# A change to a kernel

A Trainium2 kernel in raw Bass. Each change is traced through the code before it is run; then its result is given, and at the end why.

## The inputs

From the reference program:

~~~python
kernel_name = 'mk_prb_d1_jaxref_r8_3d9be5'
~~~

The reference program's inputs, by name, type and shape:

~~~text
L0_attn_x: float32 [16, 256, 128]
L0_attn_Wq: float32 [8, 8]
L0_attn_Wk: float32 [8, 8]
L0_attn_Wv: float32 [8, 8]
L0_ffn_gate_w: float32 [128, 16]
L0_ffn_gate_b: float32 [16]
L0_ffn_w1: float32 [16, 128, 176]
L0_ffn_b1: float32 [16, 176]
L0_ffn_w3: float32 [16, 128, 176]
L0_ffn_b3: float32 [16, 176]
L0_ffn_w2: float32 [16, 176, 128]
L0_ffn_b2: float32 [16, 128]
L0_ffn_sw1: float32 [128, 352]
L0_ffn_sb1: float32 [352]
L0_ffn_sw3: float32 [128, 352]
L0_ffn_sb3: float32 [352]
L0_ffn_sw2: float32 [352, 128]
L0_ffn_sb2: float32 [128]
~~~

## The kernel

This version passes the check below. Parts that the changes do not touch are left out, as marked.

~~~python
import concourse.bass as bass
from concourse import mybir
from contextlib import ExitStack
ALU = mybir.AluOpType
ACT = mybir.ActivationFunctionType
AX = mybir.AxisListType
F32 = mybir.dt.float32
F32R = mybir.dt.float32r
BF16 = mybir.dt.bfloat16
I32 = mybir.dt.int32
U32 = mybir.dt.uint32
P = 128
C, T = 16, 256
N = C * T
NT = N // P
GT = 4
NG = NT // GT
GW = GT * P
QT = 2 * GT
POOLED = (4, 5)
HT = NT // 2
H, D = 16, 8
NE, F = 16, 176
FH = F // 2
FP = 96
SP3 = 112
F2 = 2 * F
SF = 352
SCH = [(0, 128), (128, 128), (256, 96)]
NB = len(SCH)
NS = (2 * N + NE * (P - 1)) // P
UN = 20
FULL = 17
HELD = 4
BEHIND = 6
EHELD = 8
NP = (NS + 1) // 2
UP_BANK = (0, 2)
X_BANK, AT_BANK, DN_BANK = (2, 5, 5, 5, 5, 6), 7, 4
ROW = P + 16
TOK, CWT = P + 1, P + 2
RS = N // P + 1
ND = NS - 2 * N // P
NSL = NE * RS + ND
NZ = NE + ND
PB = 8
PP = P // PB
NZC = (NZ + PB - 1) // PB * PB
CL, NC = 2, NT // 2
YX = 8
DONE = (HT, HT + 8, HT + 12, HT + 14, NT)
LV = len(DONE) + 1
TAIL = tuple((c, 2) for c in range(0, C - 2, 2)) + ((C - 2, 1), (C - 1, 1))
LOOP_ADDS = (0, 1, 2, 3, 4)
TAIL_PE = 5
TAIL_DVE = (6, 7, 8)
ADD_AT = tuple(range(64, 84))
COVER = tuple((2 * t * P + NE * (P - 1)) // P for t in DONE)
FETCH = {67: (0,), 69: (1,), 71: (2,), 73: (3,)}
FINAL = {6: 3, 7: 4, 8: 5}
NW = 11
KEPT = 5
WP = P - 1
EARLY = ((2, 3), (5, 6))
EG = 7
G_BANK = (4, 7)
PACE_UP = {0: 4, 1: 5, 4: 6, 14: 8, 18: 9, 20: 10, 23: 11, 25: 12, 27: 13, 42: 16, 43: 17, 48: 18, 49: 19, 54: 20, 56: 21, 58: 22, 59: 23, 62: 24}
PACE_Y = {12: 1, 17: 2, 22: 3, 28: 4, 29: 5, 34: 6, 35: 7, 37: 8}
PACE_Z = {10: 1, 16: 2, 39: 4, 46: 5, 52: 6}
EPS = 1e-5
BIG = 3.0e38
WQ = NE * F2 // NW
NBIAS = NE * F2
K_ID, K_BLK, K_U, K_ONE = 0, 128, 256, 384
K_REV = 512
K_SLOT = K_REV + NE
K_EOFF = K_SLOT + 1
K_TOK = K_EOFF + NE
K_TOK2 = K_TOK + NT
K_PAD = K_TOK2 + NT
K_RND = K_PAD + NZC
K_STEP = K_RND + LV * NE
K_GW = K_STEP + LV * NE
K_GB = K_GW + NE
K_SB = K_GB + NE
K_HL = K_SB + 2 * NB
KW = K_HL + NE
WARM = 9
NY = 2 * N + NZ * P
class Chain:
    def __init__(self, eng, sem):
        self.eng, self.sem, self.base, self.n = eng, sem, 0, 0
    def did(self, ins):
        ins.then_inc(self.sem, 1)
        self.n += 1
    def sync(self, ins=None):
        if ins is not None:
            self.did(ins)
        self.eng.wait_ge(self.sem, self.base + self.n)
    def turn(self, start, it, per):
        self.base, self.n = start + it * per, 0
    def after(self, total):
        self.base, self.n = 0, total
def build(nc, d):
    ctx = ExitStack()
    with ctx:
        def sb(name, shape, dt=F32):
            return ctx.enter_context(nc.sbuf_tensor(name, shape, dt))
        def sem(name):
            return ctx.enter_context(nc.semaphore(name))
        xslot = nc.dram_tensor("xslot", (NSL * P, ROW), F32).ap()
        ydram = nc.dram_tensor("ydram", (NY, P), F32).ap()
        vdram = nc.dram_tensor("vdram", (1, C * P), F32).ap()
        bdram = nc.dram_tensor("bdram", (2, NBIAS), F32).ap()
        wdram = nc.dram_tensor("wdram", (1, NBIAS), F32).ap()
# ... lines 116 to 118 left out
        X = sb("X", [P, NT, P])
        XR = sb("XR", [P, NT, ROW])
# ... lines 121 to 170 left out
        sS = sb("sS", [P, 2, NB, GW])
# ... lines 172 to 174 left out
        def landing(c, w):
            flat, n = (XR[:].rearrange("p t r -> p (t r)"), c) if c < YX else (xnT, c - YX)
            return flat[:, n * 2 * CL * P:(n + w) * 2 * CL * P].rearrange("p (t k e) -> p t k e", k=2, e=P)
        RX = fw[:, 0:UN * ROW].rearrange("p (u r) -> p u r", r=ROW)
        prod_w = prod[:].rearrange("p b w -> p (b w)")
# ... lines 180 to 184 left out
        PS = ctx.enter_context(nc.psum_tensor("PS", [P, 8, 512], F32))
# ... lines 186 to 188 left out
        def over_e(col):
            return col.rearrange("p (t a) -> p t a", a=1).to_broadcast([P, HT, NE])
        l_x = [sem(f"l_x{g}") for g in range(NG)]
        l_kc, l_ws, l_sw, l_s2, l_w2, l_b = (sem(n) for n in ("l_kc", "l_ws", "l_sw", "l_s2", "l_w2", "l_b"))
        cd, ca, cp = sem("cd"), sem("ca"), sem("cp")
# ... lines 194 to 198 left out
        s_cum, s_tot, s_rk, s_em, s_idx, s_cw, s_pad, s_sl, s_slt = (
            sem(n) for n in ("s_cum", "s_tot", "s_rk", "s_em", "s_idx", "s_cw", "s_pad", "s_sl", "s_slt"))
        s_up, s_sg, s_si, s_sm, s_z, s_zc, s_zt, s_za = (sem(n) for n in ("s_up", "s_sg", "s_si", "s_sm", "s_z", "s_zc", "s_zt", "s_za"))
        s_at, s_ax = sem("s_at"), sem("s_ax")
        k_s1, k_r1 = (sem(n) for n in ("k_s1", "k_r1"))
        d_sc = [[[sem(f"d_sc{k}{h}{q}") for q in range(2)] for h in range(2)] for k in range(2)]
        d_rx = [sem(f"d_rx{u}") for u in range(UN // 2)]
        d_y = [sem(f"d_y{u}") for u in range(UN)]
        r_tp, r_xh, r_xl, r_up, r_sg, r_a, r_at, r_att, r_dn, r_y = (
            sem(n) for n in ("r_tp", "r_xh", "r_xl", "r_up", "r_sg", "r_a", "r_at", "r_att", "r_dn", "r_y"))
        d_yl = [sem(f"d_yl{i}") for i in range(len(TAIL))]
        d_o = sem("d_o")
        r_f, r_fs = sem("r_f"), sem("r_fs")
        s_fin, s_l1, s_l2 = sem("s_fin"), sem("s_l1"), sem("s_l2")
        s_land = sem("s_land")
        s_wh, s_wl = sem("s_wh"), sem("s_wl")
        l_wn, k_wn, d_wn, d_wb, d_wa = (sem(n) for n in ("l_wn", "k_wn", "d_wn", "d_wb", "d_wa"))
        s_f1, s_f2 = sem("s_f1"), sem("s_f2")
        s_alt, k_tok = sem("s_alt"), sem("k_tok")
        x_v = d["x"].rearrange("(c p b) e -> p c (b e)", p=P, b=CL)
        out_v = d["out"].rearrange("(c p b) e -> p c (b e)", p=P, b=CL)
        y_v = ydram[0:2 * N, :].rearrange("(p t k) e -> p t k e", t=NT, k=2)
        xs_v = xslot.rearrange("(s p) r -> s p r", p=P)
        def steps(run, between={}):
            for p in range(-1, NP + 2):
                if p in between:
                    between[p]()
                run(p)
        def has(p):
            return 0 <= p < NP
        def width(p):
            return min(2, NS - 2 * p)
        def ups(p, lo, hi):
            return PS[:, UP_BANK[p % 2]:UP_BANK[p % 2] + width(p), lo:hi]
        def x_bank(p):
            return PS[:, X_BANK[p if p < 4 else 4 + p % 2], 0:width(p) * P]
        def z_bank(g):
            return 5 if g < 2 else 4 if g < NG - 1 else 6
        block = ctx.enter_context(nc.Block(no_gpsimd_drain=True))
        @block.sync
        def _(sp):
            def load_x(g):
                sp.dma_start(X[:, g * GT:(g + 1) * GT, :].rearrange("p (c b) e -> p c (b e)", b=CL),
                             x_v[:, g * GT // CL:(g + 1) * GT // CL, :]).then_inc(l_x[g], 16)
            for g in range(2):
                load_x(g)
            sp.dma_start(wneg[:], d["w13"][WP:P, :].rearrange("a (p w) -> (a p) w", p=P)).then_inc(l_wn, 16)
            load_x(2)
            sp.dma_start(kc[:], d["kc"]).then_inc(l_kc, 16)
            load_x(3)
            sp.dma_start(sw13[:], d["sw13"]).then_inc(l_sw, 16)
            for g in range(4, NG):
                load_x(g)
            sp.dma_start(wbd[:].rearrange("p a b -> p (a b)"), d["wqk"]).then_inc(l_ws, 16)
            sp.dma_start(sw2[:, 0:2, :], d["sw2"][0:256, :].rearrange("(c p) n -> p c n", p=P)).then_inc(l_s2, 16)
            sp.dma_start(sw2[0:SP3, 2, :], d["sw2"][256:256 + SP3, :]).then_inc(l_s2, 16)
            sp.dma_start(braw[:], d["biases"]).then_inc(l_b, 16)
            sp.wait_ge(k_wn, 1)
            sp.dma_start(wdram.rearrange("a (p w) -> (a p) w", p=P), wneg[:]).then_inc(d_wn, 16)
            sp.wait_ge(k_fz, 2)
            fz_v = fz.rearrange("p (c w) -> p c w", w=PB * ROW)
            for q in range(NE, NZ, PB):
                n = min(PB, NZ - q)
                sp.dma_start(xs_v[NE * RS + q - NE:NE * RS + q - NE + n].rearrange("s (p b) r -> (s p) (b r)", b=PB),
                             fz_v[0:n * PP, q // PB, :]).then_inc(d_fill, 16)
            sp.wait_ge(d_wn, 16)
            sp.dma_start(w13, wdram.to_broadcast([P, NBIAS])).then_inc(d_wb, 16)
            sp.wait_ge(k_bl, 1)
            for k, part in enumerate((bhi, blo)):
                sp.dma_start(bdram[k].rearrange("(p w) -> p w", p=P), part[:].bitcast(F32)).then_inc(d_bst, 16)
            sp.wait_ge(s_vs, 1)
# ... lines 270 to 288 left out
            def scattered(h):
                for k in range(2):
                    for q in range(2):
                        sp.wait_ge(d_sc[k][h][q], 16 * QT)
            held = [sp.alloc_register(f"slot{v}") for v in range(HELD)]
            def load(j, u, used):
                if j % HELD == 0:
                    n = min(HELD, NS - j)
                    sp.reg_load(held[0:n], emi[1:2, j:j + n])
                if used is not None:
                    sp.wait_ge(d_y[u], 16 * used)
                sl = sp.snap(held[j % HELD], min_val=0, max_val=NSL - 1)
                sp.dma_start(RX[:, u, :], xs_v[bass.ds(sl, 1)].rearrange("s p r -> p (s r)")).then_inc(d_rx[u // 2], 16)
# ... lines 302 to 310 left out
            def fetch(i):
                c, w = TAIL[i]
                sp.dma_start(landing(c, w), y_v[:, c * CL:(c + w) * CL, :, :]).then_inc(d_yl[i], 16)
# ... lines 314 to 324 left out
            def store_added(i):
                c, w = TAIL[i]
                sp.wait_ge(s_l2, 2 * LOOP_ADDS.index(i) + 2)
                sp.dma_start(out_v[:, c:c + w, :],
                             X[:, c * CL:(c + w) * CL, :].rearrange("p (c b) e -> p c (b e)", b=CL)).then_inc(d_o, 16)
# ... lines 330 to 345 left out
        def _(pool):
            ch = Chain(pool, cp)
            def landed(j):
                pool.wait_ge(d_y[j % UN], 16 * (j // UN + 1))
                pool.sem_inc(s_land, 1)
# ... lines 351 to 363 left out
                             kc[:, K_PAD:K_PAD + NZC].bitcast(I32).rearrange("p (s a) -> p s a", a=1)).then_inc(k_fz, 1)
            ch.did(pool.tensor_copy(XR[:, :, TOK:TOK + 1].bitcast(I32),
                                    kc[:, K_TOK:K_TOK + NT].bitcast(I32).rearrange("p (s a) -> p s a", a=1)))
            pool.tensor_copy(alt[:, :, 0:1].bitcast(I32),
                             kc[:, K_TOK2:K_TOK2 + NT].bitcast(I32).rearrange("p (s a) -> p s a", a=1)).then_inc(k_tok, 1)
            pool.wait_ge(l_ws, 16)
            pool.tensor_tensor(wbd[:], wbd[:], kc[:, K_BLK:K_BLK + P].rearrange("p (a b) -> p a b", a=1)
                               .to_broadcast([P, 3, P]), ALU.mult).then_inc(k_wbd, 1)
            for g in POOLED:
                pool.wait_ge(s_rs, g // 2 + 1)
                for t in range(g * GT, (g + 1) * GT):
                    ins = pool.tensor_scalar(XR[:, t, 0:P], X[:, t, :], mv[:, t, 0:1], rstd[:, t:t + 1],
                                             ALU.subtract, ALU.mult)
                ins.then_inc(s_xp, 1)
            pool.wait_ge(d_wb, 16)
            pool.dma_start(w13, d["w13"], accum_op=ALU.add, max_dma_last_dim=NBIAS).then_inc(d_wa, 16)
            ch.sync()
            n = 0
            for h in range(2):
                for k in range(2):
                    pool.wait_ge(s_idx, 2 * h + k + 1)
                    pool.wait_ge(s_cw, 2 * h + k + 1)
                    for q in range(2):
                        part = slice(h * HT + q * QT, h * HT + (q + 1) * QT)
                        if k == 1:
                            pool.wait_ge(s_alt, 2 * (2 * h + q) + 2)
                        for t in range(part.start, part.stop):
                            if n in PACE_UP:
                                pool.wait_ge(s_up, PACE_UP[n])
                            if n in PACE_Y:
                                pool.wait_ge(s_y, PACE_Y[n])
                            if n in PACE_Z:
                                pool.wait_ge(s_z, PACE_Z[n])
                            pool.indirect_dma_start(xslot, bass.IndirectOffsetOnAxis(ap=idx[:, k, t:t + 1], axis=0),
                                                    XR[:, t, :], None).then_inc(d_sc[k][h][q], 16)
                            n += 1
            for p in range(NP):
                pool.wait_ge(r_y, p + 1)
                for j in range(2 * p, 2 * p + width(p)):
                    v = j % UN
                    if j >= BEHIND:
                        landed(j - BEHIND)
                    pool.indirect_dma_start(ydram, bass.IndirectOffsetOnAxis(ap=RX[:, v, TOK:TOK + 1].bitcast(I32), axis=0),
                                            yb[:, v, :], None).then_inc(d_y[v], 16)
            for j in range(NS - BEHIND, NS):
                landed(j)
        @block.vector
        def _(dve):
            ch = Chain(dve, cd)
            def stats(g):
                dve.wait_ge(l_x[g], 16)
                for t in range(g * GT, (g + 1) * GT):
                    ins = dve.bn_stats(st[:, t, :], X[:, t, :])
                ch.sync(ins)
                for t in range(g * GT, (g + 1) * GT):
                    ins = dve.bn_aggr(mv[:, t, :], st[:, t, :])
                ins.then_inc(s_var, 1)
            def invert(q):
                dve.wait_ge(s_std, q + 1)
                v = rstd[:, q * QT:(q + 1) * QT]
                dve.reciprocal(v, v).then_inc(s_rs, 1)
            def norm(g):
                dve.wait_ge(s_rs, g // 2 + 1)
                for t in range(g * GT, (g + 1) * GT):
                    ins = dve.tensor_scalar(XR[:, t, 0:P], X[:, t, :], mv[:, t, 0:1], rstd[:, t:t + 1],
                                            ALU.subtract, ALU.mult)
                ins.then_inc(s_xn, 1)
            def half(h):
                return slice(h * HT, (h + 1) * HT)
            def flat(v, h):
                return v[:, half(h)].rearrange("p t e -> p (t e)")
            def first(h):
                v = half(h)
                at = PS[:, G_BANK[h], 0:HT * NE].rearrange("p (t e) -> p t e", e=NE)
                dve.wait_ge(s_gl, (h + 1) * NG // 2)
                ch.sync(dve.tensor_reduce(sm[:, MX, v], at, AX.X, ALU.max))
                dve.tensor_tensor(lg[:, v], at, over_e(sm[:, MX, v]), ALU.subtract).then_inc(s_dl, 1)
# ... lines 441 to 447 left out
            def second(h):
                v = half(h)
                dve.tensor_reduce(sm[:, MX2, v], lg2[:, v], AX.X, ALU.max).then_inc(s_m2, 1)
                dve.wait_ge(s_m2, h + 1)
                ch.sync(dve.tensor_tensor(eq[:, v], lg2[:, v], over_e(sm[:, MX2, v]), ALU.is_equal))
                ch.sync(dve.tensor_tensor(eq[:, v], eq[:, v], rev_b, ALU.mult))
            def third(h):
                v = half(h)
                ch.sync(dve.tensor_reduce(sm[:, R2, v], eq[:, v], AX.X, ALU.max))
                ch.sync(dve.tensor_tensor(m2[:, v], over_e(sm[:, R2, v]), rev_b, ALU.is_equal))
                ch.sync(dve.tensor_tensor(mbf[:, h], m1[:, v].rearrange("p t e -> p e t"),
                                          m2[:, v].rearrange("p t e -> p e t"), ALU.add))
            def weigh(h):
                v = half(h)
                dve.wait_ge(s_exg, 2 * h + 2)
                ch.sync(dve.tensor_reduce(sm[:, SUM, v], ex[:, v], AX.X, ALU.add))
                dve.reciprocal(XR[:, v, CWT:CWT + 1], sm[:, SUM, v].rearrange("p (t a) -> p t a", a=1)).then_inc(s_cw, 1)
                dve.wait_ge(s_cw, 2 * h + 1)
                dve.tensor_tensor(alt[:, v, 1:2], sm[:, CW2, v].rearrange("p (t a) -> p t a", a=1),
                                  XR[:, v, CWT:CWT + 1], ALU.mult).then_inc(s_cw, 1)
            def rank(h):
                dve.wait_ge(k_keep, 1)
                dve.tensor_tensor_scan(cum[:, h].rearrange("p e t -> p (e t)"), keep.rearrange("p e t -> p (e t)"),
                                       mbf[:, h].rearrange("p e t -> p (e t)"), 0.0, ALU.mult, ALU.add).then_inc(s_cum, 1)
            def index(k, h):
                v = half(h)
                m, r = ((m1, R1), (m2, R2))[k]
                dve.wait_ge(s_rk, h + 1)
                if k:
                    dve.wait_ge(s_idx, 2 * h + k)
                ch.sync(dve.tensor_tensor(eq[:, v], PS[:, 4, h * HT * NE:(h + 1) * HT * NE].rearrange("p (e t) -> p t e", e=NE),
                                          m[:, v], ALU.mult))
                dve.tensor_reduce(idx[:, k, v], eq[:, v], AX.X, ALU.max).then_inc(s_idx, 1)
# ... lines 481 to 509 left out
            dve.tensor_tensor(blo[:], braw[:], bhi[:].bitcast(F32), ALU.subtract).then_inc(k_bl, 1)
            def slot_table():
                level, ends, left = (se[:, k, :] for k in range(3))
                lv, lf, size = (v.rearrange("p (k e) -> p k e", e=NE) for v in (level, left, sz[:]))
                slot_no = kc[0:NS, K_SLOT:K_SLOT + 1]
                dve.wait_ge(s_tot, 1)
                dve.tensor_tensor(padr[:], PS[0:1, 4, (LV - 1) * NE:LV * NE], kc[0:1, K_EOFF:K_EOFF + NE], ALU.add).then_inc(s_pad, 1)
                ch.sync(dve.tensor_tensor(ntl[:], PS[:, 4, 0:LV * NE], kc[:, K_RND:K_RND + LV * NE], ALU.add))
                ch.sync(dve.tensor_scalar(ntl[:], ntl[:], 7, None, ALU.arith_shift_right))
                ch.sync(dve.tensor_copy(level, ntl[:]))
                ch.did(dve.tensor_copy(size[:, 0, :], lv[:, 0, :]))
                ch.did(dve.tensor_tensor(size[:, 1:LV, :], lv[:, 1:LV, :], lv[:, 0:LV - 1, :], ALU.subtract))
                ch.sync(dve.tensor_scalar(left, level, -1.0, float(RS), ALU.mult, ALU.add))
                ch.did(dve.tensor_tensor(lf[:, 1:LV, 0:NE - 1], lf[:, 1:LV, 0:NE - 1], lv[:, 0:LV - 1, 1:NE], ALU.add))
                ch.did(dve.scalar_tensor_tensor(out=lf[:, 0:LV - 1, NE - 1], in0=lv[:, 0:LV - 1, 0], scalar=-float(NE * RS),
                                                in1=lf[:, 0:LV - 1, NE - 1], op0=ALU.add, op1=ALU.add))
                ch.sync(dve.tensor_tensor_scan(ends, kc[:, K_ONE:K_ONE + LV * NE], sz[:], 0.0, ALU.mult, ALU.add))
                ch.sync(dve.tensor_tensor(ge[:, 2, :], slot_no.to_broadcast([NS, LV * NE]), ends[0:NS], ALU.is_ge))
                ch.did(dve.tensor_tensor(ge[:, 0, :], ge[:, 2, :], kc[0:NS, K_STEP:K_STEP + LV * NE], ALU.mult))
                ch.sync(dve.tensor_tensor(ge[:, 1, :], ge[:, 2, :], left[0:NS], ALU.mult))
                ch.sync(dve.tensor_reduce(slf[:], ge[:, 0:2, :], AX.X, ALU.add))
                ch.sync(dve.tensor_scalar(slf[:, 0:1], slf[:, 0:1], float(NE - 1), float(F2), ALU.min, ALU.mult))
                dve.tensor_tensor(slf[:, 1:2], slf[:, 1:2], slot_no, ALU.add).then_inc(s_sl, 1)
            def final_waits():
                reach = se[0:1, 1, :].rearrange("p (k e) -> p k e", e=NE)[:, LV - len(FINAL):LV, NE - 1:NE]
                dve.tensor_scalar(fin[:].rearrange("p (k j) -> p k j", j=1), reach, 1.0, None, ALU.max).then_inc(s_fin, 1)
            def second_place(h, q):
                v = slice(h * HT + q * QT, h * HT + (q + 1) * QT)
                dve.wait_ge(k_tok, 1)
                dve.wait_ge(d_sc[0][h][q], 16 * QT)
                dve.tensor_copy(XR[:, v, TOK:TOK + 1].bitcast(I32), alt[:, v, 0:1].bitcast(I32)).then_inc(s_alt, 1)
                dve.wait_ge(s_cw, 2 * h + 2)
                dve.tensor_copy(XR[:, v, CWT:CWT + 1], alt[:, v, 1:2]).then_inc(s_alt, 1)
            def slots():
                dve.wait_ge(s_slt, 1)
                dve.tensor_copy(emi[:], PS[0:2, 4, LV * NE:LV * NE + NS]).then_inc(s_em, 1)
            def gated(g, b):
                for c, (_, m) in enumerate(SCH):
                    dve.wait_ge(s_si, g * NB + c + 1)
                    for w in (slice(0, GW // 2), slice(GW // 2, GW)):
                        ins = dve.tensor_tensor(sS[0:m, b, c, w], sS[0:m, b, c, w], sG[0:m, b, c, w], ALU.mult)
                    ins.then_inc(s_sm, 1)
            def gated_up(g, c):
                m, k, b = SCH[c][1], (c + g) % 2, g % 2
                dve.wait_ge(s_sg, g * NB + c + 2 * NB + 1)
                dve.scalar_tensor_tensor(out=sS[0:m, b, c, :], in0=PS[0:m, 2 + k, :], scalar=sbc[0:m, c, 1:2],
                                         in1=sS[0:m, b, c, :], op0=ALU.add, op1=ALU.mult).then_inc(s_sm, 1)
            def add_z(g):
                dve.wait_ge(s_zt, g + 1)
                v = X[:, g * GT:(g + 1) * GT, :].rearrange("p t e -> p (t e)")
                dve.tensor_tensor(v, PS[:, z_bank(g), :], v, ALU.add).then_inc(s_za, 1)
            def attend_product(g, k):
                c = g * 2 + k
                prv = pr[:, c, :].rearrange("p (b h) -> p b h", b=2).rearrange(
                    "p b (h a) -> p b h a", a=1).to_broadcast([P, 2, H, D])
                vbv = Vb[:, c:c + 1, :].rearrange("p a (h e) -> p a h e", h=H).to_broadcast([P, 2, H, D])
                return dve.tensor_tensor(ap[:, k, :].rearrange("p (b h e) -> p b h e", b=2, h=H), prv, vbv, ALU.mult)
            def attend_part(n):
                c = n // 2
                if n % 2 == 0:
                    if c >= 2:
                        dve.wait_ge(s_ax, c - 1)
                    attend_product(c // 2, c % 2).then_inc(s_at, 1)
                else:
                    dve.wait_ge(s_at, c + 1)
                    dve.wait_ge(s_za, c // 2 + 1)
                    v = X[:, c * CL:(c + 1) * CL, :].rearrange("p t e -> p (t e)")
                    dve.tensor_tensor(v, ap[:, c % 2, :], v, ALU.add).then_inc(s_ax, 1)
            def score(g):
                dve.wait_ge(s_y, g + 1)
                if g >= 2:
                    ch.sync()
                dve.tensor_tensor(prod[:, g % 2, :].rearrange("p (t e) -> p t e", t=GT),
                                  PS[:, 6 + g % 2, :].rearrange("p (t e) -> p t e", t=GT),
                                  XR[:, g * GT:(g + 1) * GT, 0:P], ALU.mult).then_inc(s_pr, 1)
            def tally(g):
                dve.wait_ge(s_pr, g + 1)
                ch.did(dve.tensor_reduce(sc[:, g * GT * H:(g + 1) * GT * H],
                                         prod[:, g % 2, :].rearrange("p (r d) -> p r d", d=D), AX.X, ALU.add))
            def split(q):
                dve.wait_ge(s_wh, q + 1)
                for at in (q * WQ, q * WQ + WQ // 2):
                    cols = slice(at, at + WQ // 2)
                    ins = dve.tensor_tensor(w13l[0:WP, cols], w13[0:WP, cols], w13h[0:WP, cols].bitcast(F32), ALU.subtract)
                ins.then_inc(s_wl, 1)
            def shift_scores():
                ch.sync()
                sc_v = sc[:].rearrange("p (c r) -> p c r", c=C)
                ch.sync(dve.tensor_reduce(mxa[:], sc_v.rearrange("p c r -> p r c"), AX.X, ALU.max))
                dve.tensor_tensor(sd[:], sc_v, mxa[:].rearrange("p (a r) -> p a r", a=1).to_broadcast([P, C, 2 * H]),
                                  ALU.subtract).then_inc(s_ds, 1)
            def shares():
                dve.wait_ge(s_exa, 1)
                ch.sync(dve.tensor_reduce(mxa[:], pr.rearrange("p c r -> p r c"), AX.X, ALU.add))
                ch.sync(dve.reciprocal(mxa[:], mxa[:]))
                ch.sync(dve.tensor_tensor(pr, pr,
                                          mxa[:].rearrange("p (a r) -> p a r", a=1).to_broadcast([P, C, 2 * H]), ALU.mult))
                dve.wait_ge(d_vb, 16)
            gated(0, 0)
            first(1)
            second(1)
            gated(1, 1)
            add_z(0)
            weigh(1)
            gated_up(2, 0)
            third(1)
            gated_up(2, 1)
            rank(1)
            add_z(1)
            score(0)
            second_place(0, 0)
            index(0, 1)
            index(1, 1)
            tally(0)
            gated_up(2, 2)
            split(0)
            gated_up(3, 0)
            score(1)
            tally(1)
            gated_up(3, 1)
            split(1)
            score(2)
            slot_table()
            second_place(0, 1)
            gated_up(3, 2)
            split(2)
            score(3)
            slots()
            final_waits()
            tally(2)
            score(4)
            tally(3)
            tally(4)
            split(3)
            add_z(2)
            gated_up(4, 0)
            gated_up(4, 1)
            score(5)
            score(6)
            tally(5)
            gated_up(4, 2)
            tally(6)
            score(7)
            tally(7)
            shift_scores()
            split(4)
            add_z(3)
            shares()
            gated_up(5, 0)
            gated_up(5, 1)
            split(5)
            add_z(4)
            gated_up(5, 2)
            split(6)
            gated_up(6, 0)
            split(7)
            gated_up(6, 1)
            second_place(1, 0)
            gated_up(6, 2)
            split(8)
            add_z(5)
            gated_up(7, 0)
            gated_up(7, 1)
            split(9)
            gated_up(7, 2)
            split(10)
            dve.wait_ge(s_wl, NW)
            def low(p):
                q, w = 2 * (p % 2), width(p)
                dve.wait_ge(r_xh, p + 1)
                dve.tensor_tensor(rxl[:, q:q + w, :].rearrange("p b e -> p (b e)"), x_bank(p),
                                  rxh[:, q:q + w, :].rearrange("p b e -> p (b e)").bitcast(F32), ALU.subtract).then_inc(r_xl, 1)
            def run(p):
                if has(p):
                    q, w = 2 * (p % 2), width(p)
                    dve.wait_ge(r_sg, p + 1)
                    dve.tensor_tensor(ra[:, q:q + w, :], sg[:, q:q + w, :], ups(p, F, F2), ALU.mult).then_inc(r_a, 1)
                if has(p + 2):
                    low(p + 2)
                if has(p - 2):
                    w, v = width(p - 2), 2 * (p - 2) % UN
                    dve.wait_ge(r_dn, p - 1)
                    dve.tensor_tensor(yb[:, v:v + w, :], PS[:, DN_BANK, 0:w * P].rearrange("p (b e) -> p b e", e=P),
                                      RX[:, v:v + w, CWT:CWT + 1].to_broadcast([P, w, P]), ALU.mult).then_inc(r_y, 1)
            def dense_six():
                add_z(6)
            def add_rows(n):
                i, b, k = LOOP_ADDS[n // 4], n // 2 % 2, n % 2
                c, w = TAIL[i]
                o = X[:, (c + b) * CL:(c + b + 1) * CL, :]
                rows = landing(c, w)[:, b * CL:(b + 1) * CL, k, :]
                if k:
                    dve.wait_ge(s_l1, n // 2 + 1)
                else:
                    dve.wait_ge(d_yl[i], 16)
                dve.tensor_tensor(o, rows, o, ALU.add).then_inc(s_l2 if k else s_l1, 1)
            low(0)
            for p in range(-1, NP + 2):
                if p == 0:
                    dve.wait_ge(s_z, NG - 1)
                if p == 1:
                    second_place(1, 1)
                    dense_six()
                    dve.wait_ge(s_z, NG)
                    dve.memset(turned[64:96], 1.0).then_inc(k_r1, 1)
                if p == 2:
                    add_z(7)
                run(p)
                if 2 <= p < 2 + C:
                    attend_part(2 * p - 4)
                    attend_part(2 * p - 3)
                for n, at in enumerate(ADD_AT):
                    if at // 2 == p:
                        add_rows(n)
            for n, i in enumerate(TAIL_DVE):
                c, w = TAIL[i]
                o = X[:, c * CL:(c + w) * CL, :]
                dve.wait_ge(d_yl[i], 16)
                dve.tensor_tensor(o, landing(c, w)[:, :, 0, :], o, ALU.add).then_inc(s_f1, 1)
                dve.wait_ge(s_f1, n + 1)
                dve.tensor_tensor(o, o, landing(c, w)[:, :, 1, :], ALU.add).then_inc(s_f2, 1)
        @block.scalar
        def _(act):
            def early(n):
                g, c = n // NB, n % NB
                m = SCH[c][1]
                act.wait_ge(s_up, n + 1)
                act.activation(sS[0:m, g, c, :], PS[0:m, EARLY[n % 2][0], :], ACT.Identity, bias=sbc[0:m, c, 0:1]).then_inc(s_sg, 1)
                act.activation(sG[0:m, g, c, :], PS[0:m, EARLY[n % 2][1], :], ACT.Identity, bias=sbc[0:m, c, 1:2]).then_inc(s_sg, 1)
            def silus(g):
                for c, (_, m) in enumerate(SCH):
                    act.wait_ge(s_sg, 2 * (g * NB + c) + 2)
                    act.activation(sS[0:m, g, c, :], sS[0:m, g, c, :], ACT.Silu).then_inc(s_si, 1)
            def shifted_exp(h):
                act.wait_ge(s_dl, h + 1)
                v = slice(h * HT, (h + 1) * HT)
                act.activation(ex[:, v, :].rearrange("p t e -> p (t e)"), lg[:, v, :].rearrange("p t e -> p (t e)"), ACT.Exp).then_inc(s_exg, 1)
            def deviation(q):
                act.wait_ge(s_var, 2 * q + 2)
                act.activation(rstd[:, q * QT:(q + 1) * QT], mv[:, q * QT:(q + 1) * QT, 1], ACT.Sqrt,
                               bias=eps[:, 0:1]).then_inc(s_std, 1)
            def copies(g):
                act.wait_ge(s_tp, g + 1)
                for k in range(2):
                    act.activation(xnT[:, g * GW + k * T:g * GW + (k + 1) * T], PS[:, g % 2, k * T:(k + 1) * T],
                                   ACT.Copy, accum_out=xsum[:, 2 * g + k:2 * g + k + 1]).then_inc(s_xt, 1)
            def second_exp(h):
                act.wait_ge(s_m2, h + 1)
                act.activation(sm[:, CW2, h * HT:(h + 1) * HT], sm[:, MX2, h * HT:(h + 1) * HT], ACT.Exp).then_inc(s_exg, 1)
            def gates(g, c):
                m, b = SCH[c][1], g % 2
                k = (c + g) % 2
                act.wait_ge(s_up, g * NB + c + 1)
                act.activation(sS[0:m, b, c, :], PS[0:m, k, :], ACT.Silu, bias=sbc[0:m, c, 0:1]).then_inc(s_sg, 1)
            def z_copy(g):
                act.wait_ge(s_z, g + 1)
                act.activation(zT[:, g % 2, :], PS[:, z_bank(g), :], ACT.Copy).then_inc(s_zc, 1)
            def high(q):
                if q == 0:
                    act.wait_ge(d_wa, 16)
                cols = slice(q * WQ, (q + 1) * WQ)
                act.activation(w13h[0:WP, cols], w13[0:WP, cols], ACT.Copy).then_inc(s_wh, 1)
# ... lines 772 to 780 left out
            copies(3)
            deviation(2)
            early(1)
            deviation(3)
            shifted_exp(0)
            early(2)
            early(3)
            second_exp(0)
            copies(4)
            early(4)
            copies(5)
            act.wait_ge(l_b, 16)
            act.activation(bhi[:], braw[:], ACT.Copy).then_inc(k_bh, 1)
            silus(0)
            copies(6)
            copies(7)
            early(5)
            act.wait_ge(k_mbd, 1)
            act.activation(mbd[:], PS[:, 0, 0:P], ACT.Copy).then_inc(k_mbd, 1)
            act.wait_ge(s_v, 1)
            act.activation(vS[:], PS[0:C, 1, 0:P], ACT.Copy).then_inc(s_vs, 1)
            silus(1)
            shifted_exp(1)
            second_exp(1)
            z_copy(0)
            gates(2, 0)
            gates(2, 1)
            z_copy(1)
            gates(2, 2)
            gates(3, 0)
            high(0)
            gates(3, 1)
            high(1)
            gates(3, 2)
            high(2)
            high(3)
            z_copy(2)
            gates(4, 0)
            gates(4, 1)
            gates(4, 2)
            high(4)
            act.wait_ge(s_ds, 1)
            act.activation(pr.rearrange("p c r -> p (c r)"), sd[:].rearrange("p c r -> p (c r)"), ACT.Exp,
                           scale=float(P) ** -0.5).then_inc(s_exa, 1)
            z_copy(3)
            gates(5, 0)
            gates(5, 1)
            high(5)
            z_copy(4)
            gates(5, 2)
            gates(6, 0)
            high(6)
            high(7)
            z_copy(5)
            gates(6, 1)
            gates(6, 2)
            high(8)
            gates(7, 0)
            gates(7, 1)
            high(9)
            gates(7, 2)
            high(10)
            def upper(p):
                q, w = 2 * (p % 2), width(p)
                act.wait_ge(r_tp, p + 1)
                act.activation(rxh[:, q:q + w, :].rearrange("p b e -> p (b e)"), x_bank(p), ACT.Copy).then_inc(r_xh, 1)
            def run(p):
                if has(p):
                    q, w = 2 * (p % 2), width(p)
                    act.wait_ge(r_up, p + 1)
                    act.activation(sg[:, q:q + w, :], ups(p, 0, F), ACT.Silu).then_inc(r_sg, 1)
                if has(p + 2):
                    upper(p + 2)
                if has(p - 1):
                    b, w = (p - 1) % 2, width(p - 1)
                    act.wait_ge(r_at, p)
                    if p == 1:
                        act.wait_ge(k_r1, 1)
                    act.activation(raT[0:FH, b, 0:2 * w * P], PS[0:FH, AT_BANK, 0:2 * w * P], ACT.Copy).then_inc(r_att, 1)
            upper(0)
            steps(run, {0: lambda: z_copy(6), 1: lambda: z_copy(7)})
            c, w = TAIL[TAIL_PE]
            act.wait_ge(r_f, 1)
            act.activation(X[:, c * CL:(c + w) * CL, :].rearrange("p t e -> p (t e)"), PS[:, 0, :], ACT.Copy).then_inc(r_fs, 1)
            act.wait_ge(r_fs, 1)
            act.dma_start(out_v[:, c:c + w, :],
                          X[:, c * CL:(c + w) * CL, :].rearrange("p (c b) e -> p c (b e)", b=CL)).then_inc(d_o, 16)
            c, w = TAIL[TAIL_DVE[0]]
            act.wait_ge(s_f2, 1)
            act.dma_start(out_v[:, c:c + w, :],
                          X[:, c * CL:(c + w) * CL, :].rearrange("p (c b) e -> p c (b e)", b=CL)).then_inc(d_o, 16)
        @block.tensor
        def _(pe):
            def turn(g):
                if g in POOLED:
                    pe.wait_ge(s_xp, POOLED.index(g) + 1)
                else:
                    pe.wait_ge(s_xn, g + 1 - sum(o < g for o in POOLED))
                if g >= 2:
                    pe.wait_ge(s_xt, 2 * g - 2)
                for t in range(GT):
                    ins = pe.transpose(PS[:, g % 2, t * P:(t + 1) * P], XR[:, g * GT + t, 0:P], ident)
                ins.then_inc(s_tp, 1)
            def bias(h):
                pe.matmul(PS[:, G_BANK[h], 0:HT * NE].rearrange("p (t e) -> p t e", e=NE), kc[0:1, K_ONE:K_ONE + P],
                          gb.rearrange("p (a e) -> p a e", a=1).to_broadcast([1, HT, NE]), start=True, stop=False)
            def logits(g):
                pe.wait_ge(s_xt, 2 * g + 2)
                for t in range(g * GT, (g + 1) * GT):
                    k = t % HT
                    ins = pe.matmul(PS[:, G_BANK[t // HT], k * NE:(k + 1) * NE], xnT[:, t * P:(t + 1) * P], gw, start=False, stop=(k == HT - 1))
                ins.then_inc(s_gl, 1)
            def rank(h):
                at = PS[:, 4, h * HT * NE:(h + 1) * HT * NE].rearrange("p (e t) -> p e t", e=NE)
                pe.wait_ge(k_bf, 1)
                pe.wait_ge(s_cum, h + 1)
                pe.matmul(at, lbf[:], mbf[:, h], start=True, stop=False)
                pe.matmul(at, obf[0:2, :], eob[:].rearrange("p (e a) -> p e a", a=1).to_broadcast([2, NE, HT]), start=False, stop=False)
                if h:
                    pe.matmul(at, obf[:], cum[:, 0, :, HT - 1:HT].to_broadcast([P, NE, HT]), start=False, stop=False)
                pe.matmul(at, obf[:], cum[:, h], start=False, stop=True).then_inc(s_rk, 1)
            def project(g):
                if g >= 2:
                    pe.wait_ge(s_pr, g - 1)
                for t in range(GT):
                    tile = g * GT + t
                    ins = pe.matmul(PS[:, 6 + g % 2, t * P:(t + 1) * P], xnT[:, tile * P:(tile + 1) * P], mbd[:],
                                    start=True, stop=True)
                ins.then_inc(s_y, 1)
            def up(g, c):
                f, m = SCH[c]
                k = (c + g) % 2
                if g == 2 and c < 2:
                    pe.wait_ge(s_sg, 4 * NB - 2)
                else:
                    pe.wait_ge(s_sm, g * NB + c - 1)
                xv = xnT[:, g * GW:(g + 1) * GW]
                pe.matmul(PS[0:m, k, :], sw1[:, f:f + m], xv, start=True, stop=True)
                pe.matmul(PS[0:m, 2 + k, :], sw3[:, f:f + m], xv, start=True, stop=True).then_inc(s_up, 1)
            def early(n):
                f, m = SCH[n % NB]
                if n >= 2:
                    pe.wait_ge(s_sg, 2 * n - 2)
                xv = xnT[:, (n // NB) * GW:(n // NB + 1) * GW]
                pe.matmul(PS[0:m, EARLY[n % 2][0], :], sw1[:, f:f + m], xv, start=True, stop=True)
                pe.matmul(PS[0:m, EARLY[n % 2][1], :], sw3[:, f:f + m], xv, start=True, stop=True).then_inc(s_up, 1)
            def down(g):
                b = g % 2
                pe.wait_ge(s_sm, g * NB + NB)
                if g == 2:
                    pe.wait_ge(s_em, 1)
                elif g and g < NG - 1:
                    pe.wait_ge(s_za, g)
                for c, (_, m) in enumerate(SCH):
                    k = m + (c == NB - 1)
                    ins = pe.matmul(PS[:, z_bank(g), :], sw2[0:k, c, :], sS[0:k, b, c, :], start=(c == 0), stop=(c == NB - 1))
                ins.then_inc(s_z, 1)
            def back(g):
                pe.wait_ge(s_zc, g + 1)
                for t in range(GT):
                    ins = pe.transpose(PS[:, z_bank(g), t * P:(t + 1) * P], zT[:, g % 2, t * P:(t + 1) * P], ident)
                ins.then_inc(s_zt, 1)
            pe.wait_ge(k_warm, 2)
            for _ in range(WARM):
                pe.matmul(PS[:, 3, 0:2 * P], prod[:, 0, 0:P], prod[:, 0, 0:2 * P], start=True, stop=True)
            pe.wait_ge(l_kc, 16)
            turn(0)
            bias(0)
            turn(1)
            logits(0)
            logits(1)
            pe.wait_ge(l_sw, 16)
            early(0)
            turn(2)
            turn(3)
            early(1)
            logits(2)
            logits(3)
            early(2)
            early(3)
            turn(4)
            early(4)
            bias(1)
            logits(4)
            turn(5)
            rank(0)
            early(5)
            logits(5)
            turn(6)
            turn(7)
            logits(6)
            logits(7)
            pe.wait_ge(k_wbd, 1)
            pe.wait_ge(s_xt, 2 * NG)
            pe.matmul(PS[:, 0, 0:P], wbd[:, 0, :], wbd[:, 1, :], start=True, stop=True).then_inc(k_mbd, 1)
            pe.matmul(PS[0:C, 1, 0:P], xsum[:], wbd[:, 2, :], start=True, stop=True).then_inc(s_v, 1)
            pe.wait_ge(s_sg, 4 * NB)
            pe.wait_ge(k_s1, 1)
            pe.wait_ge(l_s2, 32)
            down(0)
            pe.wait_ge(k_mbd, 2)
            up(2, 0)
            back(0)
            project(0)
            pe.wait_ge(s_vs, 1)
            up(2, 1)
            down(1)
            pe.wait_ge(s_dl, 2)
            project(1)
            up(2, 2)
            back(1)
            rank(1)
            up(3, 0)
            pe.wait_ge(s_idx, 4)
            for k in range(LV):
                at = PS[:, 4, k * NE:(k + 1) * NE]
                ins = pe.matmul(at, obf[:], cum[:, 0, :, HT - 1], start=True, stop=(k < 2))
                if k >= 2:
                    ins = pe.matmul(at, obf[:], cum[:, 1, :, DONE[k - 1] - HT - 1], start=False, stop=True)
            ins.then_inc(s_tot, 1)
            project(2)
            up(3, 1)
            up(3, 2)
            up(4, 0)
            project(3)
            pe.wait_ge(s_sl, 1)
            pe.matmul(PS[0:2, 4, LV * NE:LV * NE + NS], slf[:], ident[0:NS, 0:NS], start=True, stop=True).then_inc(s_slt, 1)
            project(4)
            up(4, 1)
            down(2)
            project(5)
            project(6)
            back(2)
            up(4, 2)
            project(7)
            down(3)
            up(5, 0)
            back(3)
            up(5, 1)
            down(4)
            up(5, 2)
            back(4)
            up(6, 0)
            down(5)
            up(6, 1)
            back(5)
            up(6, 2)
            up(7, 0)
            up(7, 1)
            up(7, 2)
            pe.wait_ge(s_sm, NG * NB - 1)
            held = [pe.alloc_register(f"expert{v}") for v in range(EHELD)]
            def read_experts(p):
                v, n = 2 * p % EHELD, min(4, NS - 2 * p)
                pe.reg_load(held[v:v + n], emi[0:1, 2 * p:2 * p + n])
            value = {}
            def expert(j):
                value[j] = pe.snap(held[j % EHELD], min_val=0, max_val=(NE - 1) * F2)
                return value[j]
            def turn_rows(p):
                if 2 <= p <= 4:
                    pe.wait_ge(r_xl, p)
                v = 2 * p
                pe.wait_ge(d_rx[v % UN // 2], 32 * (v // UN) + 16 * width(p))
                for i in range(width(p)):
                    j = v + i
                    ins = pe.transpose(x_bank(p)[:, i * P:(i + 1) * P], RX[:, j % UN, 1:P + 1], ident)
                ins.then_inc(r_tp, 1)
            def run(p):
                if has(p):
                    q = 2 * (p % 2)
                    if p == 0:
                        pe.wait_ge(s_wl, NW)
                        pe.wait_ge(s_sm, NG * NB)
                        pe.wait_ge(d_bup, 32)
                        pe.wait_ge(l_w2, 16)
# ... lines 1057 to 1067 left out
                if has(p - 1):
                    q = 2 * ((p - 1) % 2)
                    pe.wait_ge(r_a, p)
                    if p == 1:
                        pe.wait_ge(s_pr, NG)
                    else:
                        pe.wait_ge(r_att, p - 1)
                    for i in range(width(p - 1)):
# ... lines 1076 to 1079 left out
                if has(p - 2):
# ... lines 1081 to 1083 left out
                    if p == 2:
                        pe.wait_ge(s_za, NG)
                    if p > 2:
                        pe.wait_ge(r_y, p - 2)
# ... lines 1088 to 1095 left out
            def last_two():
                down(7)
                back(6)
            turn_rows(0)
            steps(run, {0: lambda: down(6), 1: last_two, 2: lambda: back(7)})
            pe.wait_ge(r_a, NP)
            c, w = TAIL[TAIL_PE]
# ... lines 1103 to 1107 left out
def constants():
# ... lines 1109 to 1127 left out
    k[:, K_STEP + NE - 1:K_STEP + (LV - 1) * NE:NE] = 1 - NE
    return k
def arrays_of(inp):
    import numpy as np
# ... lines 1132 to 1148 left out
    r = {
        "x": a["L0_attn_x"].reshape(N, P),
        "kc": kc,
        "wqk": np.concatenate([np.tile(a["L0_attn_Wq"], (H, H)), np.tile(a["L0_attn_Wk"], (H, H)),
                               np.tile(a["L0_attn_Wv"].T, (H, H))], axis=1),
# ... lines 1154 to 1157 left out
    }
    return {n: np.ascontiguousarray(v) for n, v in r.items()}
def program(nc, arrays):
    d = {n: nc.dram_tensor(f"in_{n}", v.shape, mybir.dt.from_np(v.dtype), kind="ExternalInput").ap()
         for n, v in arrays.items()}
    d["out"] = nc.dram_tensor("out_0", (N, P), F32, kind="ExternalOutput").ap()
    build(nc, d)
def kernel(**inputs):
    import concourse.bacc as bacc
    from concourse.bass_utils import run_bass_kernel_spmd
    arrays = arrays_of(inputs)
    nc = bacc.Bacc("TRN2", target_bir_lowering=False, num_devices=1)
    program(nc, arrays)
    r = run_bass_kernel_spmd(nc, [{f"in_{n}": v for n, v in arrays.items()}], core_ids=[0])
    return r.results[0]["out_0"].reshape(C, T, P)
~~~

## The check

Each version is built for the chip and then run in the instruction-level simulator with its race detector on. The run must end, and the outputs must be finite and agree with the reference within bounds. A version can fail by a data race, a semaphore race, a deadlock, NaN or inf, wrong values, a read of memory that it has not written, or a refusal by the build. The simulator fills memory that was never written with NaN and refuses most reads of bytes that still belong to an earlier tile.

## Change 1, to the kernel above

~~~diff
--- before.py
+++ after.py
@@ -64,9 +64,10 @@
 EARLY = ((2, 3), (5, 6))
 EG = 7
 G_BANK = (4, 7)
-PACE_UP = {0: 4, 1: 5, 4: 6, 14: 8, 18: 9, 20: 10, 23: 11, 25: 12, 27: 13, 42: 16, 43: 17, 48: 18, 49: 19, 54: 20, 56: 21, 58: 22, 59: 23, 62: 24}
-PACE_Y = {12: 1, 17: 2, 22: 3, 28: 4, 29: 5, 34: 6, 35: 7, 37: 8}
-PACE_Z = {10: 1, 16: 2, 39: 4, 46: 5, 52: 6}
+PACE_UP = {0: 5, 2: 6, 14: 8, 18: 9, 21: 10, 24: 11, 25: 12, 31: 14, 37: 15, 41: 16, 44: 17, 49: 19}
+PACE_Y = {13: 1, 17: 2, 22: 3, 27: 4, 30: 5, 34: 7, 38: 8}
+PACE_Z = {11: 1, 16: 2, 33: 3, 40: 4, 46: 5, 51: 6}
+PACE_T = {12: 1, 19: 2, 35: 3, 43: 4, 48: 5}
 EPS = 1e-5
 BIG = 3.0e38
 WQ = NE * F2 // NW
@@ -394,6 +395,8 @@
                                 pool.wait_ge(s_y, PACE_Y[n])
                             if n in PACE_Z:
                                 pool.wait_ge(s_z, PACE_Z[n])
+                            if n in PACE_T:
+                                pool.wait_ge(s_zt, PACE_T[n])
                             pool.indirect_dma_start(xslot, bass.IndirectOffsetOnAxis(ap=idx[:, k, t:t + 1], axis=0),
                                                     XR[:, t, :], None).then_inc(d_sc[k][h][q], 16)
                             n += 1
@@ -615,60 +618,61 @@
             third(1)
             gated_up(2, 1)
             rank(1)
+            second_place(0, 0)
             add_z(1)
             score(0)
-            second_place(0, 0)
             index(0, 1)
             index(1, 1)
             tally(0)
             gated_up(2, 2)
-            split(0)
             gated_up(3, 0)
             score(1)
             tally(1)
             gated_up(3, 1)
-            split(1)
             score(2)
+            gated_up(3, 2)
+            second_place(0, 1)
             slot_table()
-            second_place(0, 1)
-            gated_up(3, 2)
-            split(2)
-            score(3)
             slots()
             final_waits()
+            score(3)
             tally(2)
             score(4)
-            tally(3)
-            tally(4)
-            split(3)
-            add_z(2)
             gated_up(4, 0)
             gated_up(4, 1)
+            tally(3)
             score(5)
+            add_z(2)
+            tally(4)
             score(6)
+            gated_up(4, 2)
             tally(5)
-            gated_up(4, 2)
+            split(0)
+            score(7)
             tally(6)
-            score(7)
+            gated_up(5, 0)
             tally(7)
+            add_z(3)
             shift_scores()
-            split(4)
-            add_z(3)
-            shares()
-            gated_up(5, 0)
+            split(1)
             gated_up(5, 1)
-            split(5)
+            split(2)
+            second_place(1, 0)
+            split(3)
             add_z(4)
             gated_up(5, 2)
+            split(4)
+            shares()
+            gated_up(6, 0)
+            split(5)
+            gated_up(6, 1)
             split(6)
-            gated_up(6, 0)
+            gated_up(6, 2)
             split(7)
-            gated_up(6, 1)
-            second_place(1, 0)
-            gated_up(6, 2)
-            split(8)
+            second_place(1, 1)
             add_z(5)
             gated_up(7, 0)
+            split(8)
             gated_up(7, 1)
             split(9)
             gated_up(7, 2)
@@ -708,7 +712,6 @@
                 if p == 0:
                     dve.wait_ge(s_z, NG - 1)
                 if p == 1:
-                    second_place(1, 1)
                     dense_six()
                     dve.wait_ge(s_z, NG)
                     dve.memset(turned[64:96], 1.0).then_inc(k_r1, 1)
@@ -813,20 +816,20 @@
             high(1)
             gates(3, 2)
             high(2)
+            gates(4, 0)
             high(3)
+            gates(4, 1)
             z_copy(2)
-            gates(4, 0)
-            gates(4, 1)
+            high(4)
             gates(4, 2)
-            high(4)
+            z_copy(3)
+            gates(5, 0)
+            gates(5, 1)
+            z_copy(4)
             act.wait_ge(s_ds, 1)
             act.activation(pr.rearrange("p c r -> p (c r)"), sd[:].rearrange("p c r -> p (c r)"), ACT.Exp,
                            scale=float(P) ** -0.5).then_inc(s_exa, 1)
-            z_copy(3)
-            gates(5, 0)
-            gates(5, 1)
             high(5)
-            z_copy(4)
             gates(5, 2)
             gates(6, 0)
             high(6)
@@ -991,6 +994,7 @@
             back(1)
             rank(1)
             up(3, 0)
+            project(2)
             pe.wait_ge(s_idx, 4)
             for k in range(LV):
                 at = PS[:, 4, k * NE:(k + 1) * NE]
@@ -998,15 +1002,14 @@
                 if k >= 2:
                     ins = pe.matmul(at, obf[:], cum[:, 1, :, DONE[k - 1] - HT - 1], start=False, stop=True)
             ins.then_inc(s_tot, 1)
-            project(2)
             up(3, 1)
             up(3, 2)
             up(4, 0)
             project(3)
+            project(4)
+            up(4, 1)
             pe.wait_ge(s_sl, 1)
             pe.matmul(PS[0:2, 4, LV * NE:LV * NE + NS], slf[:], ident[0:NS, 0:NS], start=True, stop=True).then_inc(s_slt, 1)
-            project(4)
-            up(4, 1)
             down(2)
             project(5)
             project(6)
~~~

### Trace

1. Hunks in order.
 - PACE_UP, PACE_Y and PACE_Z get new values, and PACE_T is new; they hold back the Pool scatters `n` = 0..63 on `s_up`, `s_y`, `s_z`, `s_zt`.
 - Pool gains `pool.wait_ge(s_zt, PACE_T[n])`.
 - DVE main list: `second_place`, `split`, `score`, `tally`, `add_z`, `gated_up`, `shares`, `slots` are reordered (sS, prod, XR, X, w13l; banks 2-7). `second_place(1, 1)` leaves the expert loop.
 - ACT: `gates(4,0)` and `gates(4,1)` now precede `z_copy(2)`; `z_copy(3)`, `gates(5,0)`, `gates(5,1)`, `z_copy(4)` precede the Exp on `s_ds` (sS, zT, pr).
 - PE: `project(2)` goes before the `s_idx` wait; `project(4)` and `up(4,1)` go before the `s_sl` wait (banks 6, 1, 3).

2. Pool paces. `s_up` is 6 after `early`, 7-9 for group 2, 10-12 for 3, 13-15 for 4, 16-18 for 5, 19-21 for 6.
 - `second_place(0,0)` needs n = 0..7, paced by `s_up` 5 and 6, both from `early`.
 - `second_place(0,1)` needs n ≤ 15: `s_z` 1, `s_zt` 1, `s_y` 1, `s_up` 8. PE issues all of these before `up(3,0)`.
 - `second_place(1,0)` needs n ≤ 39: `s_z` 3, `s_y` 7 and 8, `s_zt` 3, `s_up` 15, plus `s_alt` 2 and 4. `project(7)` needs `s_pr` 6, which is `score(5)`, earlier on DVE.
 - `second_place(1,1)` needs n ≤ 47: `s_z` 5 is `down(4)`, which needs `s_za` 4, which is `add_z(3)`, also earlier.
 No cycle here.

3. PE against DVE. `project(2)` waits `s_pr` ≥ 1, from `score(0)`, which DVE issues before `index`. `project(4)` waits `s_pr` ≥ 3, from `score(2)`, before `slot_table`. `up(4,1)` waits `s_sm` ≥ 12, from `gated_up(3,2)`, now before `slot_table`. `slots()` then gets `s_slt`. The chain advances.

4. prod is two-deep: does `score(4)` overwrite an unreduced half? `tally(2)` precedes `score(4)`, and `score` calls `ch.sync()` for g ≥ 2. The pairs `tally(3)`/`score(5)`, `tally(4)`/`score(6)` and `tally(5)`/`score(7)` stand in that order too. Each half is free.

5. ACT order: can `z_copy(4)` before the `s_ds` wait hang? It needs `down(4)`, hence `add_z(3)`, which DVE issues before `shift_scores`. `add_z(3)` needs `back(3)` and `z_copy(3)`, both reachable. It cannot.

6. The moved `gates(4,0)` writes `sS[0:m, b, c, :]` with b = 4 % 2 = 0, c = 0. Group 2 uses the same half: `gated_up(2,0)` left its product in `sS[.., 0, 0, :]`, and `down(2)` reads `sS[0:k, b, c, :]` with b = 0. What holds the write until that read is over?
 - `gates` has one wait, `act.wait_ge(s_up, g * NB + c + 1)`, here 13. That value comes from `up(4,0)`.
 - On PE the order is `up(4,0)`, `project(3)`, `project(4)`, `up(4,1)`, wait `s_sl`, slot transpose, `down(2)`. So `s_up` = 13 arrives before `down(2)` is issued.
 - Before the change ACT ran `z_copy(2)` first, whose `act.wait_ge(s_z, g + 1)` (3) is satisfied only by `down(2)`. Now ahead of `gates(4,0)` come only `gates(3,2)` and `high(2)`, and `high` waits for nothing once `d_wa` has passed.

7. Could an indirect wait order them the other way? `down(2)` waits `s_sm` ≥ 9 and `s_em` ≥ 1. `s_em` comes from `slots()`, and DVE has by then waited on `s_sg` only up to `gated_up(3,2)`, that is 9+2+6+1 = 18. `gates(4,0)` raises `s_sg` to 19, first awaited by `gated_up(4,0)`, after `slots()`, `score(3)` and `score(4)`. Nothing on PE before `down(2)` depends on 19. The ACT write and the PE read are unordered both ways.

8. `gates(4,1)` waits `s_up` ≥ 14, from `up(4,1)`, now also ahead of `down(2)`; it writes `sS[.., 0, 1, :]`, read by `down(2)` at c = 1. Same conflict. `gates(4,2)` follows `z_copy(2)` and is safe. `gates(5,0)` follows `up(5,0)`, which follows `down(3)` on PE; the Trainium skill's PSUM page says matmuls start and complete in program order, so that half is safe.

9. The later `split` and `shares` touch w13l and pr, whose allocations are in left-out lines, so possible overlap there stays open.

10. Weighing: the slots and paces advance, so no hang is expected. The sS half-0 overwrite exists on every schedule, since no semaphore links `gates(4,0)` to `down(2)`. In time the ACT write would likely land before the read and spoil group 2 as well, but the race detector should report the unordered pair first. The forecast is a data race on sS.

Verdict before the run: it fails with a data race (chance of passing: 3 in 100).

### Result

The version failed with a data race.

~~~text
RaceCondition: Single-core race (core 0)
READ(sS) without proper synchronization with prior op WRITE(sS) which is Activation instruction #58, but this READ is only synchronized with Activation instructions through #56.
Prior Instruction I-2497 : ACT Activation wait:S[s_up]>=13 out=[dt.float32@sS_set:[[3072, 128], [1, 512]]] in=[dt.float32@PS_set:[[4096, 128], [1, 512]], dt.float32@kc_set+865:[[887, 128], [1, 1]], 1, 0] func=ActivationFunctionType.Silu  update:S[s_sg]++1
Current Instruction I-3009 :  PE Matmult wait:S[s_em]>=1 out=[dt.float32@PS_set+2048:[[4096, 128], [1, 512]]] in=[dt.float32@sS_set:[[3072, 128], [1, 512]], dt.float32@sw2_set:[[384, 128], [1, 128]]] start_tensor_calc=True stop_tensor_calc=False tile_size=(128, 128) tile_position=(0, 0) 
~~~

## Trying a fix

Steps 6 to 8 found it: I-2497, waiting `s_up` >= 13, is `gates(4, 0)` (Activation #58), and I-3009, waiting `s_em` >= 1, is the first matmul of `down(2)`, synchronized only through #56. Moving `z_copy(2)` back ahead restores the `s_z` >= 3 wait for both gates.

~~~diff
--- before.py
+++ after.py
@@ -817,8 +817,8 @@
             gates(3, 2)
             high(2)
+            high(3)
+            z_copy(2)
             gates(4, 0)
-            high(3)
             gates(4, 1)
-            z_copy(2)
             high(4)
             gates(4, 2)
~~~

`z_copy(2)` waits for `down(2)`, so `gates(4, 0)` and `gates(4, 1)` now write after its reads. `down(2)` needs `slots()`, which precedes `gated_up(4, 0)` on DVE, and `up(4, 1)` needs only `s_sm` 12, so no cycle arises. Groups 5 to 7 keep their order through `z_copy` or PE order. The remaining risk is an overlap among left-out allocations that the first race hid; it looks small. Chance of passing: 88 in 100.

The patched version passed the check.

The run confirms that no reported race, deadlock or wrong value is left once `z_copy(2)` stands ahead of `gates(4, 0)` and `gates(4, 1)`; the patched version was not run on a chip. The patch cures the fault. It gives up one part of the change, both gates ahead of `z_copy(2)`, which is the part that made the race; `high(4)` keeps its new place before `gates(4, 2)`. The feared overlap of left-out allocations was a guess, and no race came of it in this run.

## Why change 1 failed

The rule, from the message and the code: a write that reuses a buffer must be ordered behind its last read. In the original kernel that order was carried by the position of `z_copy(2)` on ACT, not by a wait inside `gates`, so moving the call took it away.

A chip would be harmed too: ACT need not wait, while `down(2)` waits for `slots()`, so group 2 likely takes group 4's gate (not run).

The trace in hindsight. The forecast was right, and by the reported cause. Step 6 decided it, and step 7 closed the indirect route; both hold. Step 8's second overwrite, `gates(4,1)` on chunk 1, follows from the code but is not in the message; the patched version orders it too, since `z_copy(2)` now precedes both gates. Step 9 rested on left-out lines; the failing run left its doubt about w13l and pr open, and the patched version, with the same `split` and `shares` order, passed without a race there. Step 10 says too much in "the sS half-0 overwrite exists on every schedule": the missing order does, but the overwrite spoils group 2 only where the write lands before the read. Its timing, "would likely land before the read", fits the message, which lists the write as the prior operation, but no run tested it on a chip.

To carry over. When a list of calls on one engine is reordered around a reused buffer, find for each write into it the wait, direct or through a chain of waits and engine order, that proves the last reader of the old data finished, and check whether a moved call (here `z_copy(2)`) carried that wait.
